# A change to a kernel

A Trainium2 kernel in raw Bass. Each change is traced through the code before it is run; then its result is given, and at the end why.

## The kernel

This version passes the check below. Parts that the changes do not touch are left out, as marked.

~~~python
from contextlib import ExitStack
import concourse.bass as bass
from concourse import mybir
F32 = mybir.dt.float32
BF16 = mybir.dt.bfloat16
ALU = mybir.AluOpType
ACT = mybir.ActivationFunctionType
AX_X = mybir.AxisListType.X
P = 128
EPS = 1e-5
PRIME = 32
PARTS = 3
Q_BLOCKS = (0, 0, 0, 1, 1, 2)
K_BLOCKS = (0, 1, 2, 0, 1, 0)
def gated_xattn_expert_ffn(nc, x, ctx_512, g_xattn, g_ffn, Wq, bq, Wk, bk, Wv, bv, Wo, bo,
                           w1, w3, w2, out):
    B, LQ, D = x.shape
    LKV, C = ctx_512.shape[1:]
    H = 16
    DK = D // H
    E, _, F = w1.shape
    TOK = LQ // E
    QT, KT, DT = LQ // P, LKV // P, D // P
# ... lines 24 to 26 left out
    HG = H // 4
    SLOT = P // 4
    ROWS = len(Q_BLOCKS) * DK
    MROWS = 2
    ERING = 8
    SCALE = float(DK) ** -0.5
    assert (QT, KT, DT, C, 2 * FR) == (2, 2, 2, P, P) and B % 2 == 0 and E % 2 == 0
    def shift(i, par, d):
        return i + (par + d) // 2, (par + d) % 2
    with ExitStack() as ctx:
        def sb(name, shape, dt=F32):
            return ctx.enter_context(nc.sbuf_tensor(name, shape, dt))
        def sem(name):
            return ctx.enter_context(nc.semaphore(name))
        ident = sb("ident", [P, P])
# ... lines 42 to 45 left out
        wq_sb = sb("wq_sb", [P, DT, 2, P])
        wk_sb = sb("wk_sb", [P, 2, P])
        wv_sb = sb("wv_sb", [P, D])
        wo_sb = sb("wo_sb", [P, DT, D])
        bq_sb = sb("bq_sb", [P, 2])
        bk_sb = sb("bk_sb", [P, 2])
# ... lines 52 to 54 left out
        bias_out = sb("bias_out", [P, D])
        gates = sb("gates", [P, 2])
        tanh_g = sb("tanh_g", [P, 2])
        x_in = sb("x_in", [P, QT, D])
        ctx_in = sb("ctx_in", [P, KT, C])
        bn1 = sb("bn1", [P, QT, 6])
        mv1 = sb("mv1", [P, QT, 2])
        ln1 = sb("ln1", [P, QT])
        rstd1 = sb("rstd1", [P, QT])
        xn = sb("xn", [P, QT, D])
        xT = sb("xT", [P, DT, LQ])
        cT = sb("cT", [P, LKV])
        q_parts = sb("q_parts", [P, PARTS, 2 * LQ], BF16)
        k_parts = sb("k_parts", [P, PARTS, 2 * LKV], BF16)
        q_rest = sb("q_rest", [P, 2 * LQ])
        k_rest = sb("k_rest", [P, 2 * LKV])
        q_st = sb("q_st", [P, 2, H * LQ], BF16)
        k_st = sb("k_st", [P, 2, H * LKV], BF16)
        v_sb = sb("v_sb", [P, 2, KT, H, SLOT])
        negmax = sb("negmax", [P, 2, QT, H // 2])
        mrow = sb("mrow", [H // 2, 2, MROWS, LQ], BF16)
        probs = sb("probs", [P, ERING, KT * LQ])
        u_sb = sb("u_sb", [P, HG, LQ])
        rden = sb("rden", [P, QT, H])
        attn = sb("attn", [P, QT, D])
        aT = sb("aT", [P, DT, LQ])
        x_res = sb("x_res", [P, QT, D])
        x1 = sb("x1", [P, QT, D])
        bn2 = sb("bn2", [P, QT, 6])
# ... lines 84 to 89 stand in the diff
        w13 = sb("w13", [P, 2, DT, 2 * F])
        w2_sb = sb("w2_sb", [P, 2, FT, D])
        x1_e = sb("x1_e", [P, 2, 2, D])
        silu = sb("silu", [P, 2, B * TOK])
        hid = sb("hid", [P, 2, FT, B * TOK])
        fin = sb("fin", [P, 2, 2, D])
        psum = ctx.enter_context(nc.psum_tensor("psum", [P, 8, 512], F32))
        sT_ps = [psum[:, i, :].rearrange("p (t q) -> p t q", t=KT) for i in (0, 1)]
        max_ps = [psum[:, i, :].rearrange("p (h k) -> p h k", h=2) for i in (2, 3)]
        u_ps = [psum[:, i, :] for i in (4, 5)]
        bank_a, bank_b = psum[:, 6, :], psum[:, 7, :]
# ... lines 101 to 105 left out
        perm_done = sem("perm_done")
# ... lines 107 to 109 left out
        bias_done = sem("bias_done")
# ... lines 111 to 113 left out
        ctx_loaded = sem("ctx_loaded")
        res_loaded = sem("res_loaded")
        bn1_done = sem("bn1_done")
# ... lines 117 to 122 stand in the diff
        cT_done = sem("cT_done")
        cT_ready = sem("cT_ready")
        q_done = sem("q_done")
        k_done = sem("k_done")
        v_done = sem("v_done")
        q_high = sem("q_high")
        k_high = sem("k_high")
        q_rest_done = sem("q_rest_done")
        k_rest_done = sem("k_rest_done")
        mid_done = sem("mid_done")
        q_parts_done = sem("q_parts_done")
        k_parts_done = sem("k_parts_done")
        v_ready = sem("v_ready")
        q_laid = [sem(f"q_laid{i}") for i in range(2)]
        k_laid = [sem(f"k_laid{i}") for i in range(2)]
# ... lines 138 to 141 left out
        m_parts = sem("m_parts")
        m_laid = [sem(f"m_laid{i}") for i in range(2)]
        sT_done = sem("sT_done")
        exp_done = sem("exp_done")
        pv_done = sem("pv_done")
        u_copied = sem("u_copied")
        uT_done = sem("uT_done")
        rden_done = sem("rden_done")
        attn_ready = sem("attn_ready")
        aT_done = sem("aT_done")
        aT_ready = sem("aT_ready")
        wo_done = sem("wo_done")
        res_ready = sem("res_ready")
        x1_ready = sem("x1_ready")
        x1_stored = sem("x1_stored")
        bn2_done = sem("bn2_done")
# ... lines 158 to 163 stand in the diff
        w13_in = [sem(f"w13_in{i}") for i in range(2)]
        w2_in = [sem(f"w2_in{i}") for i in range(2)]
        x1e_in = [sem(f"x1e_in{i}") for i in range(2)]
# ... lines 167 to 177 left out
        LAID = 16 * len(Q_BLOCKS)
        def settle(eng):
            eng.sem_inc(settled, 1)
        block = ctx.enter_context(nc.Block())
        @block.sync
        def _(sp):
            for s in primed:
                sp.sem_inc(s, PRIME)
            def load_rows(b):
                sp.wait_ge(xn_ready, PRIME + b)
                settle(sp)
                sp.dma_start(x_in[:], x[bass.ds(b, 1)].rearrange("a (t p) d -> p (a t) d", p=P))\
                    .then_inc(x_loaded, 16)
                sp.wait_ge(cT_done, PRIME + b)
                settle(sp)
                sp.dma_start(ctx_in[:], ctx_512[bass.ds(b, 1)].rearrange("a (t p) d -> p (a t) d", p=P))\
                    .then_inc(ctx_loaded, 16)
            def lay_out(i, par, st, blocks, parts, ready, laid):
                b = 2 * i + par
                sp.wait_ge(ready, PRIME + b + 1)
                settle(sp)
                sp.wait_ge(sT_done, PRIME + H * b - H)
# ... lines 200 to 202 left out
            def lay_k(i, par):
                lay_out(i, par, k_st, K_BLOCKS, k_parts, k_parts_done, k_laid)
            def lay_q(i, par):
                lay_out(i, par, q_st, Q_BLOCKS, q_parts, q_parts_done, q_laid)
            def lay_max(i, par, half):
                b = 2 * i + par
                sp.wait_ge(m_parts, 2 * b + half + 1)
                for r in range(MROWS):
                    sp.dma_start(q_st[ROWS + r:ROWS + r + 1, par, half * (H // 2) * LQ:(half + 1) * (H // 2) * LQ],
                                 mrow[:, half, r, :]).then_inc(m_laid[half], 16)
            def load_weights(e, par):
                for t, (w, c0) in enumerate(((w1, 0), (w3, FM * P))):
# ... lines 215 to 218 left out
                    sp.dma_start(w13[:, par, :, c1:c1 + FR], src[:, :, FM * P:F]).then_inc(w13_in[par], 16)
            def load_down(e, par):
                src = w2[bass.ds(e, 1)]
# ... lines 222 to 229 left out
            def store_out(e, par):
                sp.wait_ge(fin_done, PRIME + e + 1)
# ... lines 232 to 236 left out
            for dst, src in ((wq_nat[:], Wq.rearrange("(k p) n -> p k n", p=P)),
# ... lines 238 to 245 left out
                             (gates[:, 1:2], g_ffn.partition_broadcast(P))):
                sp.dma_start(dst, src, allow_slow_non_contiguous=True).then_inc(weights_in, 16)
            load_rows(1)
# ... lines 249 to 283 stand in the diff
            with sp.Fori(0, E // 2 - 1) as i:
                for par in range(2):
                    e = 2 * i + par
                    sp.wait_ge(gu_done, FT * (e + 1))
                    settle(sp)
                    load_weights(e + 2, par)
                    sp.wait_ge(down_done, PRIME + e + 1)
# ... lines 291 to 296 left out
            for par in range(2):
                sp.wait_ge(out_stored[par], PRIME + 32 * (E // 2))
        @block.gpsimd
        def _(pool):
            pool.memset(ident[:], 0.0).then_inc(ident_zero, 1)
# ... lines 302 to 304 left out
            pool.affine_select(out=ident[:], in_=ident[:], compare_op=ALU.not_equal, fill=1.0, base=0,
                               pattern=[[-1, P]], channel_multiplier=1).then_inc(consts_ready, 1)
# ... lines 307 to 360 stand in the diff
            act.activation(tanh_g[:], gates[:], ACT.Tanh).then_inc(tanh_done, 1)
            act.wait_ge(consts_ready, N_CONSTS)
            act.preload_act_table_set("natural_log_exp_and_others")
            def inv_std(b, mv, ln, rstd, stats_done, ln_done, rstd_done):
                act.wait_ge(stats_done, b + 1)
                act.activation(ln[:], mv[:, :, 1], ACT.Ln, bias=eps[:, 0:1]).then_inc(ln_done, 1)
                act.wait_ge(ln_done, b + 1)
                act.activation(rstd[:], ln[:], ACT.Exp, scale=-0.5).then_inc(rstd_done, 1)
            def inv_std1(b):
                inv_std(b, mv1, ln1, rstd1, stats1_done, ln1_done, rstd1_done)
            def inv_std2(b):
                inv_std(b, mv2, ln2, rstd2, stats2_done, ln2_done, rstd2_done)
# ... lines 373 to 379 stand in the diff
                act.activation(cT[:], bank_b[:, 0:LKV], ACT.Copy).then_inc(cT_ready, 1)
            def high(b, bank, bias, parts, done, high_done):
                act.wait_ge(done, PRIME + b + 1)
                for g in range(2):
                    last = act.activation(parts[:, 0, g * LQ:(g + 1) * LQ], bank[:, g * LQ:(g + 1) * LQ],
# ... lines 385 to 452 stand in the diff
                    act.wait_ge(hid_done, PRIME + FT * e + m - 1)
                    rows = P if m < FM else FR
                    act.activation(silu[0:rows, m % 2, :], psum[0:rows, m, 0:B * TOK], ACT.Silu)\
                       .then_inc(silu_done, 1)
            gates_of(0)
            with act.Fori(0, E // 2 - 1) as i:
# ... lines 459 to 462 left out
        def _(dve):
            def stats(b, src, bn, mv, bn_done, stats_done):
                for t in range(QT):
                    last = dve.bn_stats(bn[:, t, :], src[:, t, :])
                last.then_inc(bn_done, 1)
                dve.wait_ge(bn_done, b + 1)
                settle(dve)
                for t in range(QT):
                    last = dve.bn_aggr(mv[:, t, :], bn[:, t, :])
                last.then_inc(stats_done, 1)
            def stats1(b):
                dve.wait_ge(x_loaded, 16 * (b + 1))
                dve.wait_ge(xn_ready, PRIME + b)
                stats(b, x_in, bn1, mv1, bn1_done, stats1_done)
            def rest(b, bank, bias, parts, left, high_done, parts_done, rest_done):
                dve.wait_ge(high_done, b + 1)
                dve.wait_ge(parts_done, PRIME + b)
                for g in range(2):
                    cols = slice(g * LQ, (g + 1) * LQ)
                    last = dve.scalar_tensor_tensor(out=left[:, cols], in0=bank[:, cols], scalar=bias[:, g:g + 1],
# ... lines 483 to 491 stand in the diff
                if u % 8 == 0:
                    dve.wait_ge(mT_done, PRIME + 2 * b + half - 1)
                dve.tensor_reduce(negmax[:, half, t, 2 * pair:2 * pair + 2], max_ps[u % 2], AX_X, ALU.max,
                                  negate=True).then_inc(max_done, 1)
            def max_parts(b, half):
                bank = (bank_b, bank_a)[half]
                dve.wait_ge(mT_done, PRIME + 2 * b + half + 1)
                dve.wait_ge(m_laid[half], PRIME + 16 * MROWS * b)
                dve.tensor_copy(mrow[:, half, 0, :], bank[0:H // 2, 0:LQ]).then_inc(m_high, 1)
                dve.wait_ge(m_high, 2 * b + half + 1)
                dve.tensor_tensor(mrow[:, half, 1, :], bank[0:H // 2, 0:LQ], mrow[:, half, 0, :], ALU.subtract)\
                   .then_inc(m_parts, 1)
            dve.memset(v_sb[:].rearrange("p a t h c -> p (a t h c)"), 0.0).then_inc(pads_zero, 1)
# ... lines 505 to 507 left out
            dve.memset(v_sb[:, :, :, :, DK:DK + 1].rearrange("p a t h c -> p (a t h) c"), 1.0).then_inc(pads_zero, 1)
            stats1(0)
            dve.wait_ge(weights_in, 16 * N_WEIGHTS)
            for g in range(2):
                for k in range(DT):
                    dve.tensor_copy(wq_sb[:, k, g, :].rearrange("p (d h) -> p d h", d=DK),
                                    wq_nat[:, k, :].rearrange("p (h g d) -> p g d h", g=2, d=DK)[:, g])
                last = dve.tensor_copy(wk_sb[:, g, :].rearrange("p (d h) -> p d h", d=DK),
                                       wk_nat[:].rearrange("p (h g d) -> p g d h", g=2, d=DK)[:, g])
            last.then_inc(perm_done, 1)
            dve.wait_ge(consts_ready, N_CONSTS)
# ... lines 519 to 582 stand in the diff
                    if m == 0:
                        dve.wait_ge(down_done, PRIME + e - 1)
                    if m < FM:
                        dve.tensor_tensor(hid[:, par, m, :], silu[:, m % 2, :], psum[:, m, B * TOK:2 * B * TOK],
                                          ALU.mult).then_inc(hid_done, 1)
                    else:
                        dve.tensor_tensor(hid[0:FR, par, m, :], silu[0:FR, m % 2, :], psum[FR:P, m, 0:B * TOK],
                                          ALU.mult).then_inc(hid_done, 1)
            def finish(e, i, par):
# ... lines 592 to 594 left out
                dve.scalar_tensor_tensor(out=fin[:, par].rearrange("p n d -> p (n d)"), in0=down_ps[par],
                                         scalar=tanh_g[:, 1:2], in1=x1_e[:, par].rearrange("p n d -> p (n d)"),
                                         op0=ALU.mult, op1=ALU.add).then_inc(fin_done, 1)
# ... lines 598 to 607 left out
        def _(pe):
            pe.wait_ge(consts_ready, N_CONSTS)
            def transpose_ctx(b):
                pe.wait_ge(ctx_loaded, 16 * (b + 1))
# ... lines 612 to 640 stand in the diff
                last.then_inc(v_done, 1)
            def score_max(i, par, u):
                b = 2 * i + par
                half, pair, t = u // 8, u % 8 // 2, u % 2
                if u == 0:
                    pe.wait_ge(q_laid[par], LAID * (i + 1))
                    pe.wait_ge(k_laid[par], LAID * (i + 1))
                pe.wait_ge(max_done, PRIME + 16 * b + u - 1)
                for n in range(2):
                    h = half * (H // 2) + 2 * pair + n
                    last = pe.matmul(max_ps[u % 2][:, n, :], q_st[0:ROWS, par, h * LQ + t * P:h * LQ + (t + 1) * P],
                                     k_st[0:ROWS, par, h * LKV:(h + 1) * LKV], start=True, stop=True)
                last.then_inc(max_scores, 1)
            def transpose_max(b, half):
                pe.wait_ge(max_done, PRIME + 16 * b + 8 * (half + 1))
                for t in range(QT):
# ... lines 657 to 675 stand in the diff
            last.then_inc(bvo_done, 1)
# ... lines 677 to 690 stand in the diff
                        pe.wait_ge(m_laid[h // 8], PRIME + 16 * MROWS * (b + 1))
                    pe.wait_ge(exp_done, PRIME + H * b + h - 1)
                    for t in range(KT):
                        last = pe.matmul(sT_ps[h % 2][:, t, :],
# ... lines 695 to 803 stand in the diff
                tok = x2T[:].rearrange("p k (b q) -> p k b q", b=B)[:, :, :, bass.ds(e * TOK, TOK)]
                for m in range(FT):
                    pe.wait_ge(hid_done, PRIME + FT * e + m + 1 - FT)
                    for n in range(2 if m < FM else 1):
                        c = n * FM * P + m * P if m < FM else 2 * FM * P
                        for k in range(DT):
# ... lines 810 to 851 left out
~~~

## The check

Each version is built for the chip and then run in the instruction-level simulator with its race detector on. The run must end, and the outputs must be finite and agree with the reference within bounds. A version can fail by a data race, a semaphore race, a deadlock, NaN or inf, wrong values, a read of memory that it has not written, or a refusal by the build. The simulator fills memory that was never written with NaN and refuses most reads of bytes that still belong to an earlier tile. The race detector takes semaphore waits and drains, with what follows from them, as order. Queue order serves between TensorE's matmuls and transposes, except in the row-tile case below; on another engine it does not order a compute instruction's write after an earlier compute instruction's read, whatever the distance. It also counts as data races, when nothing orders them, two engines on one PSUM bank and 32-partition quadrant, reads included; two matmuls from different row tiles of one tiling mode into one bank and quadrant; and two Pool instructions in which different Q7 cores both read or both write the same 16 partitions, the cores being counted from each operand's start partition. A wait on an engine's compute instruction covers its earlier compute instructions. Most reads of SBUF or PSUM bytes last written under another tensor's name are refused, padding included.

## Change 1, to the kernel above

~~~diff
--- before.py
+++ after.py
@@ -84,6 +84,8 @@
         mv2 = sb("mv2", [P, QT, 2])
         ln2 = sb("ln2", [P, QT])
         rstd2 = sb("rstd2", [P, QT])
+        shift1 = sb("shift1", [P, QT])
+        shift2 = sb("shift2", [P, QT])
         x2n = sb("x2n", [P, QT, D])
         x2T = sb("x2T", [P, DT, B * LQ])
         x1_dram = nc.dram_tensor("x1_dram", (B, LQ, D), F32, kind="Internal").ap()
@@ -117,6 +119,7 @@
         stats1_done = sem("stats1_done")
         ln1_done = sem("ln1_done")
         rstd1_done = sem("rstd1_done")
+        shift1_done = sem("shift1_done")
         xn_ready = sem("xn_ready")
         xT_done = sem("xT_done")
         xT_ready = sem("xT_ready")
@@ -158,6 +161,7 @@
         stats2_done = sem("stats2_done")
         ln2_done = sem("ln2_done")
         rstd2_done = sem("rstd2_done")
+        shift2_done = sem("shift2_done")
         x2n_ready = sem("x2n_ready")
         x2T_done = sem("x2T_done")
         x2T_ready = sem("x2T_ready")
@@ -249,35 +253,39 @@
             lay_k(0, 0)
             lay_q(0, 0)
             lay_k(0, 1)
+            load_rows(2)
+            lay_max(0, 0, 0)
             lay_q(0, 1)
-            lay_max(0, 0, 0)
-            lay_max(0, 0, 1)
             for e in range(2):
                 load_weights(e, e)
                 load_down(e, e)
-            def step(i, par, project, maxima):
-                b = 2 * i + par
-                if project:
-                    load_rows(b + 2)
-                sp.dma_start(x_res[:], x[bass.ds(b, 1)].rearrange("a (t p) d -> p (a t) d", p=P))\
-                    .then_inc(res_loaded, 16)
-                if project:
-                    lay_k(i + 1, par)
-                if maxima:
-                    lay_max(*shift(i, par, 1), 0)
-                if project:
-                    lay_q(i + 1, par)
-                if maxima:
-                    lay_max(*shift(i, par, 1), 1)
+            def store_x1(b):
                 sp.wait_ge(x1_ready, b + 1)
                 settle(sp)
                 sp.dma_start(x1_dram[bass.ds(b, 1)].rearrange("a (t p) d -> p (a t) d", p=P), x1[:])\
                     .then_inc(x1_stored, 16)
-            with sp.Fori(0, B // 2 - 1) as i:
-                step(i, 0, True, True)
+            def step(i, par, project, maxima, tail=True, load=True):
+                b = 2 * i + par
+                lay_max(i, par, 1)
+                if maxima:
+                    lay_max(*shift(i, par, 1), 0)
+                if tail:
+                    store_x1(b - 1)
+                sp.dma_start(x_res[:], x[bass.ds(b, 1)].rearrange("a (t p) d -> p (a t) d", p=P))\
+                    .then_inc(res_loaded, 16)
+                if load:
+                    load_rows(b + 3)
+                if project:
+                    lay_k(i + 1, par)
+                    lay_q(i + 1, par)
+            step(0, 0, True, True, tail=False)
+            with sp.Fori(0, B // 2 - 2) as i:
                 step(i, 1, True, True)
-            step(B // 2 - 1, 0, False, True)
-            step(B // 2 - 1, 1, False, False)
+                step(i + 1, 0, True, True)
+            step(B // 2 - 2, 1, True, True, load=False)
+            step(B // 2 - 1, 0, False, True, load=False)
+            step(B // 2 - 1, 1, False, False, load=False)
+            store_x1(B - 1)
             sp.wait_ge(x1_stored, PRIME + 16 * B)
             for e in range(2):
                 load_x1(e, e)
@@ -307,54 +315,63 @@
             pool.wait_ge(consts_ready, N_CONSTS)
             pool.memset(k_st[ROWS:ROWS + MROWS, :, :].bitcast(mybir.dt.uint32), 0x3F803F80).then_inc(pads_done, 1)
             pool.wait_ge(pads_done, 1)
+            def norm(src, mv, rstd, moved, moved_done, count, dst):
+                pool.tensor_tensor(moved[:], mv[:, :, 0], rstd[:], ALU.mult).then_inc(moved_done, 1)
+                pool.wait_ge(moved_done, 2 * count - 1)
+                settle(pool)
+                pool.tensor_scalar(moved[:], moved[:], -1.0, 0.0, ALU.mult, ALU.add).then_inc(moved_done, 1)
+                pool.wait_ge(moved_done, 2 * count)
+                settle(pool)
+                for t in range(QT):
+                    last = pool.tensor_scalar(dst[:, t, :], src[:, t, :], rstd[:, t:t + 1], moved[:, t:t + 1],
+                                              ALU.mult, ALU.add)
+                return last
             def norm1(b):
                 pool.wait_ge(rstd1_done, b + 1)
                 pool.wait_ge(xT_done, PRIME + b)
                 settle(pool)
-                for t in range(QT):
-                    last = pool.tensor_scalar(xn[:, t, :], x_in[:, t, :], mv1[:, t, 0:1], rstd1[:, t:t + 1],
-                                              ALU.subtract, ALU.mult)
-                last.then_inc(xn_ready, 1)
+                norm(x_in, mv1, rstd1, shift1, shift1_done, b + 1, xn).then_inc(xn_ready, 1)
+            def norm2(b):
+                pool.wait_ge(rstd2_done, b + 1)
+                pool.wait_ge(x2T_done, PRIME + b)
+                settle(pool)
+                norm(x1, mv2, rstd2, shift2, shift2_done, b + 1, x2n).then_inc(x2n_ready, 1)
             def cut(n, b, parts, rest, rest_done, parts_done):
                 pool.wait_ge(rest_done, b + 1)
                 settle(pool)
-                pool.tensor_scalar(parts[:, 1, :], rest[:], 1.0, None, ALU.mult).then_inc(mid_done, 1)
+                pool.tensor_scalar(parts[:, 1, :], rest[:], 1.0, 0.0, ALU.mult, ALU.add).then_inc(mid_done, 1)
                 pool.wait_ge(mid_done, 2 * b + n + 1)
+                settle(pool)
                 pool.tensor_tensor(parts[:, 2, :], rest[:], parts[:, 1, :], ALU.subtract).then_inc(parts_done, 1)
-            def cut_both(b):
-                cut(0, b, q_parts, q_rest, q_rest_done, q_parts_done)
-                cut(1, b, k_parts, k_rest, k_rest_done, k_parts_done)
-            norm1(0)
-            cut_both(0)
-            norm1(1)
-            pool.wait_ge(q_laid[0], LAID)
-            pool.wait_ge(k_laid[0], LAID)
-            cut_both(1)
-            def step(i, par, project):
-                b = 2 * i + par
+            def cut_k(b):
+                cut(0, b, k_parts, k_rest, k_rest_done, k_parts_done)
+            def cut_q(b):
+                cut(1, b, q_parts, q_rest, q_rest_done, q_parts_done)
+            for b in range(2):
+                norm1(b)
+                cut_k(b)
+                cut_q(b)
+            def step(b, project, tail=True):
                 if project:
                     norm1(b + 2)
-                pool.wait_ge(res_loaded, 16 * (b + 1))
-                pool.wait_ge(bias_done, 1)
-                pool.tensor_tensor(x_res[:], x_res[:], bias_out[:].unsqueeze(1).to_broadcast([P, QT, D]), ALU.add)\
-                    .then_inc(res_ready, 1)
-                if project:
-                    ip, pp = shift(i, par, 1)
-                    pool.wait_ge(q_laid[pp], LAID * (ip + 1))
-                    pool.wait_ge(k_laid[pp], LAID * (ip + 1))
-                    cut_both(b + 2)
-                pool.wait_ge(rstd2_done, b + 1)
-                pool.wait_ge(x2T_done, PRIME + b)
-                settle(pool)
-                for t in range(QT):
-                    last = pool.tensor_scalar(x2n[:, t, :], x1[:, t, :], mv2[:, t, 0:1], rstd2[:, t:t + 1],
-                                              ALU.subtract, ALU.mult)
-                last.then_inc(x2n_ready, 1)
-            with pool.Fori(0, B // 2 - 1) as i:
-                step(i, 0, True)
-                step(i, 1, True)
-            step(B // 2 - 1, 0, False)
-            step(B // 2 - 1, 1, False)
+                    cut_k(b + 2)
+                if tail:
+                    pool.wait_ge(res_loaded, 16 * b)
+                    pool.wait_ge(bias_done, 1)
+                    pool.tensor_tensor(x_res[:], x_res[:], bias_out[:].unsqueeze(1).to_broadcast([P, QT, D]),
+                                       ALU.add).then_inc(res_ready, 1)
+                if project:
+                    cut_q(b + 2)
+                if tail:
+                    norm2(b - 1)
+            step(0, True, tail=False)
+            with pool.Fori(0, B // 2 - 2) as i:
+                step(2 * i + 1, True)
+                step(2 * i + 2, True)
+            step(B - 3, True)
+            step(B - 2, False)
+            step(B - 1, False)
+            step(B, False)
         @block.scalar
         def _(act):
             act.wait_ge(weights_in, 16 * N_WEIGHTS)
@@ -373,7 +390,7 @@
             def copy_xT(b):
                 act.wait_ge(xT_done, PRIME + b + 1)
                 act.wait_ge(q_done, PRIME + b)
-                act.activation(xT[:].rearrange("p k q -> p (k q)"), bank_a, ACT.Copy).then_inc(xT_ready, 1)
+                act.activation(xT[:].rearrange("p k q -> p (k q)"), bank_b, ACT.Copy).then_inc(xT_ready, 1)
             def copy_cT(b):
                 act.wait_ge(cT_done, PRIME + b + 1)
                 act.wait_ge(v_done, PRIME + b)
@@ -385,68 +402,78 @@
                                           ACT.Identity, bias=bias[:, g:g + 1])
                 last.then_inc(high_done, 1)
             def high_q(b):
-                high(b, bank_b, bq_sb, q_parts, q_done, q_high)
+                high(b, bank_a, bq_sb, q_parts, q_done, q_high)
             def high_k(b):
-                high(b, bank_a, bk_sb, k_parts, k_done, k_high)
+                high(b, bank_b, bk_sb, k_parts, k_done, k_high)
             def copy_v(b, par):
                 act.wait_ge(v_done, PRIME + b + 1)
                 act.activation(v_sb[:, par, :, :, 0:DK],
                                bank_a.rearrange("p (t h d) -> p t h d", t=KT, h=H), ACT.Copy).then_inc(v_ready, 1)
             for b in range(2):
+                copy_cT(b)
+                if b == 1:
+                    act.wait_ge(k_laid[0], LAID)
+                high_k(b)
                 inv_std1(b)
-                copy_cT(b)
                 copy_xT(b)
                 if b == 1:
                     act.wait_ge(q_laid[0], LAID)
-                    act.wait_ge(k_laid[0], LAID)
                 high_q(b)
-                high_k(b)
                 copy_v(b, b)
-            def step(i, par, project):
+            def copy_u(b, n):
+                act.wait_ge(pv_done, PRIME + HG * b + 2 * n + 2)
+                act.wait_ge(uT_done, PRIME + QT * b)
+                act.activation(u_sb[:, 2 * n:2 * n + 2, :].rearrange("p g q -> p (g q)"), u_ps[n],
+                               ACT.Copy).then_inc(u_copied, 1)
+            def copy_aT(b):
+                act.wait_ge(aT_done, PRIME + b + 1)
+                act.wait_ge(wo_done, PRIME + b)
+                act.activation(aT[:].rearrange("p k q -> p (k q)"), bank_b, ACT.Copy).then_inc(aT_ready, 1)
+            def copy_x2T(b):
+                act.wait_ge(x2T_done, PRIME + b + 1)
+                act.activation(x2T[:, :, bass.ds(b * LQ, LQ)], bank_b.rearrange("p (k q) -> p k q", k=DT),
+                               ACT.Copy).then_inc(x2T_ready, 1)
+            def step(i, par, project, tail=True):
                 b = 2 * i + par
                 ip, pp = shift(i, par, 1)
-                def exp(h):
+                for h in range(H):
                     act.wait_ge(sT_done, PRIME + H * b + h + 1)
                     if h % 4 == 0:
                         act.wait_ge(pv_done, PRIME + HG * b + h // 4 - 1)
                     act.activation(probs[:, h % ERING, :], sT_ps[h % 2].rearrange("p t q -> p (t q)"), ACT.Exp,
                                    scale=SCALE).then_inc(exp_done, 1)
-                def copy_u(n):
-                    act.wait_ge(pv_done, PRIME + HG * b + 2 * n + 2)
-                    act.wait_ge(uT_done, PRIME + QT * b)
-                    act.activation(u_sb[:, 2 * n:2 * n + 2, :].rearrange("p g q -> p (g q)"), u_ps[n],
-                                   ACT.Copy).then_inc(u_copied, 1)
-                for h in range(H):
-                    exp(h)
+                    if project and h == 0:
+                        inv_std1(b + 2)
                     if project and h == 1:
-                        inv_std1(b + 2)
-                    if project and h == 2:
                         copy_cT(b + 2)
-                    if project and h == 5:
+                    if project and h == 4:
+                        act.wait_ge(k_laid[pp], LAID * (ip + 1))
+                        high_k(b + 2)
+                    if project and h == 6:
                         copy_xT(b + 2)
-                    if project and h == 8:
+                    if project and h == 9:
                         act.wait_ge(q_laid[pp], LAID * (ip + 1))
                         high_q(b + 2)
-                    if project and h == 9:
-                        act.wait_ge(k_laid[pp], LAID * (ip + 1))
-                        high_k(b + 2)
-                    if h == 10:
-                        copy_u(0)
-                copy_u(1)
+                    if tail and h == 11:
+                        copy_aT(b - 1)
+                    if h == 12:
+                        copy_u(b, 0)
+                copy_u(b, 1)
                 if project:
                     copy_v(b + 2, par)
-                act.wait_ge(aT_done, PRIME + b + 1)
-                act.wait_ge(wo_done, PRIME + b)
-                act.activation(aT[:].rearrange("p k q -> p (k q)"), bank_b, ACT.Copy).then_inc(aT_ready, 1)
-                inv_std2(b)
-                act.wait_ge(x2T_done, PRIME + b + 1)
-                act.activation(x2T[:, :, bass.ds(b * LQ, LQ)], bank_b.rearrange("p (k q) -> p k q", k=DT),
-                               ACT.Copy).then_inc(x2T_ready, 1)
-            with act.Fori(0, B // 2 - 1) as i:
-                step(i, 0, True)
+                if tail:
+                    inv_std2(b - 1)
+                    copy_x2T(b - 1)
+            step(0, 0, True, tail=False)
+            with act.Fori(0, B // 2 - 2) as i:
                 step(i, 1, True)
+                step(i + 1, 0, True)
+            step(B // 2 - 2, 1, True)
             step(B // 2 - 1, 0, False)
             step(B // 2 - 1, 1, False)
+            copy_aT(B - 1)
+            inv_std2(B - 1)
+            copy_x2T(B - 1)
             def gates_of(e):
                 for m in range(FT):
                     act.wait_ge(gu_done, FT * e + m + 1)
@@ -483,9 +510,9 @@
                                                     in1=parts[:, 0, cols], op0=ALU.add, op1=ALU.subtract)
                 last.then_inc(rest_done, 1)
             def rest_q(b):
-                rest(b, bank_b, bq_sb, q_parts, q_rest, q_high, q_parts_done, q_rest_done)
+                rest(b, bank_a, bq_sb, q_parts, q_rest, q_high, q_parts_done, q_rest_done)
             def rest_k(b):
-                rest(b, bank_a, bk_sb, k_parts, k_rest, k_high, k_parts_done, k_rest_done)
+                rest(b, bank_b, bk_sb, k_parts, k_rest, k_high, k_parts_done, k_rest_done)
             def row_max(b, u):
                 half, pair, t = u // 8, u % 8 // 2, u % 2
                 dve.wait_ge(max_scores, 16 * b + u + 1)
@@ -519,64 +546,69 @@
             for k in range(DT):
                 last = dve.tensor_scalar(bv_wide[:, k, :], ones[:], bv_col[:, k:k + 1], None, ALU.mult)
             last.then_inc(bvw_done, 1)
-            rest_q(0)
             rest_k(0)
             stats1(1)
+            rest_q(0)
+            rest_k(1)
             rest_q(1)
-            rest_k(1)
             for u in range(16):
                 row_max(0, u)
-                if u % 8 == 7:
-                    max_parts(0, u // 8)
+                if u == 7:
+                    max_parts(0, 0)
             dve.wait_ge(bvo_done, 1)
             dve.tensor_tensor(bias_out[:], u_ps[0][:, 0:D], bo_row[:], ALU.add).then_inc(bvw_done, 1)
             dve.wait_ge(bvw_done, 2)
             dve.wait_ge(tanh_done, 1)
             dve.tensor_scalar(bias_out[:], bias_out[:], tanh_g[:, 0:1], None, ALU.mult).then_inc(bias_done, 1)
-            def step(i, par, project, maxima):
-                b = 2 * i + par
-                def divide(t):
-                    bank = (bank_b, bank_a)[t].rearrange("p (h c) -> p h c", h=H)
-                    dve.wait_ge(uT_done, PRIME + QT * b + t + 1)
-                    dve.reciprocal(rden[:, t, :], bank[:, :, DK]).then_inc(rden_done, 1)
-                    dve.wait_ge(rden_done, QT * b + t + 1)
-                    if t == 0:
-                        dve.wait_ge(aT_done, PRIME + b)
-                    dve.tensor_tensor(attn[:, t, :].rearrange("p (h d) -> p h d", h=H), bank[:, :, 0:DK],
-                                      rden[:, t, :].unsqueeze(2).to_broadcast([P, H, DK]), ALU.mult)\
-                       .then_inc(attn_ready, 1)
-                def residual():
-                    dve.wait_ge(wo_done, PRIME + b + 1)
-                    dve.wait_ge(res_ready, b + 1)
-                    dve.wait_ge(x1_stored, PRIME + 16 * b)
-                    dve.wait_ge(x2n_ready, PRIME + b)
-                    dve.scalar_tensor_tensor(out=x1[:].rearrange("p t d -> p (t d)"), in0=bank_a,
-                                             scalar=tanh_g[:, 0:1], in1=x_res[:].rearrange("p t d -> p (t d)"),
-                                             op0=ALU.mult, op1=ALU.add).then_inc(x1_ready, 1)
-                    dve.wait_ge(x1_ready, b + 1)
-                    stats(b, x1, bn2, mv2, bn2_done, stats2_done)
+            def divide(b, t):
+                bank = bank_a.rearrange("p (h c) -> p h c", h=H)
+                dve.wait_ge(uT_done, PRIME + QT * b + t + 1)
+                dve.reciprocal(rden[:, t, :], bank[:, :, DK]).then_inc(rden_done, 1)
+                dve.wait_ge(rden_done, QT * b + t + 1)
+                if t == 0:
+                    dve.wait_ge(aT_done, PRIME + b)
+                dve.tensor_tensor(attn[:, t, :].rearrange("p (h d) -> p h d", h=H), bank[:, :, 0:DK],
+                                  rden[:, t, :].unsqueeze(2).to_broadcast([P, H, DK]), ALU.mult)\
+                   .then_inc(attn_ready, 1)
+            def residual(b):
+                dve.wait_ge(wo_done, PRIME + b + 1)
+                dve.wait_ge(res_ready, b + 1)
+                dve.wait_ge(x1_stored, PRIME + 16 * b)
+                dve.wait_ge(x2n_ready, PRIME + b)
+                dve.scalar_tensor_tensor(out=x1[:].rearrange("p t d -> p (t d)"), in0=bank_a,
+                                         scalar=tanh_g[:, 0:1], in1=x_res[:].rearrange("p t d -> p (t d)"),
+                                         op0=ALU.mult, op1=ALU.add).then_inc(x1_ready, 1)
+                dve.wait_ge(x1_ready, b + 1)
+                stats(b, x1, bn2, mv2, bn2_done, stats2_done)
+            def step(b, project, maxima, tail=True):
+                max_parts(b, 1)
                 if project:
                     stats1(b + 2)
-                    rest_q(b + 2)
+                if tail:
+                    divide(b - 1, 0)
+                if project:
                     rest_k(b + 2)
+                if tail:
+                    divide(b - 1, 1)
                 for u in range(16):
                     if maxima:
                         row_max(b + 1, u)
-                        if u == 7:
-                            max_parts(b + 1, 0)
-                    if u == 7:
-                        divide(0)
-                    if u == 8:
-                        divide(1)
-                    if u == 10:
-                        residual()
-                if maxima:
-                    max_parts(b + 1, 1)
-            with dve.Fori(0, B // 2 - 1) as i:
-                step(i, 0, True, True)
-                step(i, 1, True, True)
-            step(B // 2 - 1, 0, False, True)
-            step(B // 2 - 1, 1, False, False)
+                    if project and u == 4:
+                        rest_q(b + 2)
+                    if maxima and u == 7:
+                        max_parts(b + 1, 0)
+                    if tail and u == 8:
+                        residual(b - 1)
+            step(0, True, True, tail=False)
+            with dve.Fori(0, B // 2 - 2) as i:
+                step(2 * i + 1, True, True)
+                step(2 * i + 2, True, True)
+            step(B - 3, True, True)
+            step(B - 2, False, True)
+            step(B - 1, False, False)
+            divide(B - 1, 0)
+            divide(B - 1, 1)
+            residual(B - 1)
             def hidden(e, par):
                 for m in range(FT):
                     dve.wait_ge(silu_done, FT * e + m + 1)
@@ -612,29 +644,27 @@
                 for t in range(KT):
                     last = pe.transpose(bank_b[:, t * P:(t + 1) * P], ctx_in[:, t, :], ident[:])
                 last.then_inc(cT_done, 1)
+            def project_k(b):
+                pe.wait_ge(cT_ready, b + 1)
+                for g in range(2):
+                    last = pe.matmul(bank_b[:, g * LKV:(g + 1) * LKV], wk_sb[:, g, :], cT[:], start=True, stop=True)
+                last.then_inc(k_done, 1)
             def transpose_x(b):
                 pe.wait_ge(xn_ready, PRIME + b + 1)
+                pe.wait_ge(k_rest_done, b + 1)
                 for k in range(DT):
                     for t in range(QT):
-                        last = pe.transpose(bank_a[:, k * LQ + t * P:k * LQ + (t + 1) * P],
+                        last = pe.transpose(bank_b[:, k * LQ + t * P:k * LQ + (t + 1) * P],
                                             xn[:, t, k * P:(k + 1) * P], ident[:])
                 last.then_inc(xT_done, 1)
-            def project_q(b):
+            def project_q(b, g):
                 pe.wait_ge(xT_ready, b + 1)
-                pe.wait_ge(cT_ready, b + 1)
-                for g in range(2):
-                    for k in range(DT):
-                        last = pe.matmul(bank_b[:, g * LQ:(g + 1) * LQ], wq_sb[:, k, g, :], xT[:, k, :],
-                                         start=(k == 0), stop=(k == DT - 1))
-                last.then_inc(q_done, 1)
-            def project_k(b):
-                pe.wait_ge(cT_ready, b + 1)
-                pe.wait_ge(xT_ready, b + 1)
-                for g in range(2):
-                    last = pe.matmul(bank_a[:, g * LKV:(g + 1) * LKV], wk_sb[:, g, :], cT[:], start=True, stop=True)
-                last.then_inc(k_done, 1)
+                for k in range(DT):
+                    last = pe.matmul(bank_a[:, g * LQ:(g + 1) * LQ], wq_sb[:, k, g, :], xT[:, k, :],
+                                     start=(k == 0), stop=(k == DT - 1))
+                if g == 1:
+                    last.then_inc(q_done, 1)
             def project_v(b):
-                pe.wait_ge(k_rest_done, b + 1)
                 for t in range(KT):
                     last = pe.matmul(bank_a[:, t * D:(t + 1) * D], cT[:, t * P:(t + 1) * P], wv_sb[:],
                                      start=True, stop=True)
@@ -657,19 +687,20 @@
                     last = pe.transpose((bank_b, bank_a)[half][0:H // 2, t * P:(t + 1) * P],
                                         negmax[:, half, t, :], ident[:])
                 last.then_inc(mT_done, 1)
-            transpose_ctx(0)
-            transpose_x(0)
-            pe.wait_ge(perm_done, 1)
-            project_q(0)
-            project_k(0)
-            project_v(0)
-            pe.wait_ge(q_rest_done, 1)
-            transpose_ctx(1)
-            pe.wait_ge(v_ready, 1)
-            transpose_x(1)
-            project_q(1)
-            project_k(1)
-            project_v(1)
+            for b in range(2):
+                if b == 1:
+                    pe.wait_ge(xT_ready, 1)
+                transpose_ctx(b)
+                if b == 0:
+                    pe.wait_ge(perm_done, 1)
+                project_k(b)
+                transpose_x(b)
+                if b == 1:
+                    pe.wait_ge(v_ready, 1)
+                project_q(b, 0)
+                project_q(b, 1)
+                pe.wait_ge(q_rest_done, b + 1)
+                project_v(b)
             pe.wait_ge(bvw_done, 1)
             for k in range(DT):
                 last = pe.matmul(u_ps[0][:, 0:D], bv_wide[:, k, :], wo_sb[:, k, :], start=(k == 0), stop=(k == DT - 1))
@@ -677,14 +708,38 @@
             for u in range(16):
                 score_max(0, 0, u)
                 if u == 7:
-                    pe.wait_ge(q_rest_done, 2)
+                    pe.wait_ge(xT_ready, 2)
                     transpose_max(0, 0)
-            pe.wait_ge(v_ready, 2)
-            transpose_max(0, 1)
             pe.wait_ge(pads_done, 1)
             pe.wait_ge(pads_zero, 4)
             pe.wait_ge(bias_done, 1)
-            def step(i, par, project, maxima):
+            def transpose_u(b, t):
+                pe.wait_ge(u_copied, PRIME + 2 * b + 2)
+                for g in range(HG):
+                    last = pe.transpose(bank_a[:, g * P:(g + 1) * P], u_sb[:, g, t * P:(t + 1) * P], ident[:])
+                last.then_inc(uT_done, 1)
+            def transpose_attn(b):
+                pe.wait_ge(attn_ready, QT * b + QT)
+                for k in range(DT):
+                    for t in range(QT):
+                        last = pe.transpose(bank_b[:, k * LQ + t * P:k * LQ + (t + 1) * P],
+                                            attn[:, t, k * P:(k + 1) * P], ident[:])
+                last.then_inc(aT_done, 1)
+            def project_out(b, t):
+                pe.wait_ge(aT_ready, b + 1)
+                for k in range(DT):
+                    last = pe.matmul(bank_a[:, t * D:(t + 1) * D], aT[:, k, t * P:(t + 1) * P],
+                                     wo_sb[:, k, :], start=(k == 0), stop=(k == DT - 1))
+                if t == QT - 1:
+                    last.then_inc(wo_done, 1)
+            def transpose_x2(b):
+                pe.wait_ge(x2n_ready, PRIME + b + 1)
+                for k in range(DT):
+                    for t in range(QT):
+                        last = pe.transpose(bank_b[:, k * LQ + t * P:k * LQ + (t + 1) * P],
+                                            x2n[:, t, k * P:(k + 1) * P], ident[:])
+                last.then_inc(x2T_done, 1)
+            def step(i, par, project, maxima, tail=True, projected=True):
                 b = 2 * i + par
                 def score(h):
                     if h % 8 == 0:
@@ -695,109 +750,135 @@
                                          k_st[0:ROWS + MROWS, par, h * LKV + t * P:h * LKV + (t + 1) * P],
                                          q_st[0:ROWS + MROWS, par, h * LQ:(h + 1) * LQ], start=True, stop=True)
                     last.then_inc(sT_done, 1)
-                def values(g):
+                def values(g, t):
                     if g == 0:
                         pe.wait_ge(v_ready, b + 1)
                     pe.wait_ge(exp_done, PRIME + H * b + 4 * g + 4)
                     if g % 2 == 0:
                         pe.wait_ge(u_copied, PRIME + 2 * b + g // 2 - 1)
-                    for t in range(KT):
-                        for n in range(4):
-                            h = 4 * g + n
-                            last = pe.matmul(u_ps[g // 2][SLOT * n:SLOT * (n + 1), g % 2 * LQ:(g % 2 + 1) * LQ],
-                                             v_sb[:, par, t, h, :], probs[:, h % ERING, t * LQ:(t + 1) * LQ],
-                                             start=(t == 0), stop=(t == KT - 1))
-                    last.then_inc(pv_done, 1)
+                    for n in range(4):
+                        h = 4 * g + n
+                        last = pe.matmul(u_ps[g // 2][SLOT * n:SLOT * (n + 1), g % 2 * LQ:(g % 2 + 1) * LQ],
+                                         v_sb[:, par, t, h, :], probs[:, h % ERING, t * LQ:(t + 1) * LQ],
+                                         start=(t == 0), stop=(t == KT - 1))
+                    if t == KT - 1:
+                        last.then_inc(pv_done, 1)
                 def maxi(u):
                     if maxima:
                         score_max(*shift(i, par, 1), u)
-                def transpose_u(t):
-                    pe.wait_ge(u_copied, PRIME + 2 * b + 2)
-                    for g in range(HG):
-                        last = pe.transpose((bank_b, bank_a)[t][:, g * P:(g + 1) * P],
-                                            u_sb[:, g, t * P:(t + 1) * P], ident[:])
-                    last.then_inc(uT_done, 1)
+                if projected:
+                    pe.wait_ge(v_ready, b + 2)
+                else:
+                    pe.wait_ge(x1_ready, b - 1)
+                transpose_max(b, 1)
                 score(0)
                 score(1)
                 if project:
-                    pe.wait_ge(x2T_ready, PRIME + b)
                     pe.wait_ge(m_parts, 2 * b + 1)
+                    pe.wait_ge(x2T_ready, PRIME + b - 1)
                     transpose_ctx(b + 2)
-                for h in range(2, 6):
-                    score(h)
-                values(0)
-                if project:
+                score(2)
+                if tail:
                     pe.wait_ge(m_parts, 2 * b + 2)
+                    transpose_u(b - 1, 0)
+                score(3)
+                if project:
+                    project_k(b + 2)
+                score(4)
+                score(5)
+                values(0, 0)
+                if tail:
+                    pe.wait_ge(attn_ready, QT * b - 1)
+                    transpose_u(b - 1, 1)
+                score(6)
+                values(0, 1)
+                if project:
                     transpose_x(b + 2)
-                for h in range(6, 9):
-                    score(h)
-                if project:
-                    project_q(b + 2)
+                score(7)
+                maxi(0)
+                score(8)
+                maxi(1)
+                if project:
+                    if tail:
+                        pe.wait_ge(attn_ready, QT * b)
+                    else:
+                        pe.wait_ge(m_parts, 2 * b + 2)
+                    project_q(b + 2, 0)
+                maxi(2)
                 score(9)
-                values(1)
-                if project:
-                    project_k(b + 2)
-                maxi(0)
-                for h in range(10, 13):
-                    score(h)
-                    maxi(h - 9)
-                score(13)
-                values(2)
+                values(1, 0)
+                maxi(3)
+                score(10)
+                values(1, 1)
                 maxi(4)
-                for h in range(14, 16):
-                    score(h)
-                    maxi(h - 9)
-                values(3)
+                if project:
+                    project_q(b + 2, 1)
+                maxi(5)
+                score(11)
+                maxi(6)
+                if tail:
+                    if project:
+                        pe.wait_ge(xT_ready, b + 3)
+                    else:
+                        pe.wait_ge(x2T_ready, PRIME + b - 1)
+                    transpose_attn(b - 1)
+                score(12)
                 maxi(7)
-                if maxima:
+                if tail:
                     if project:
                         pe.wait_ge(q_rest_done, b + 3)
+                    project_out(b - 1, 0)
+                score(13)
+                if maxima:
+                    if tail:
+                        pe.wait_ge(aT_ready, b)
                     else:
-                        pe.wait_ge(x2T_ready, PRIME + b)
+                        pe.wait_ge(xT_ready, b + 3)
                     transpose_max(b + 1, 0)
-                if project:
+                if tail:
+                    project_out(b - 1, 1)
+                maxi(8)
+                values(2, 0)
+                score(14)
+                maxi(9)
+                values(2, 1)
+                score(15)
+                maxi(10)
+                if project:
+                    if tail:
+                        pe.wait_ge(x1_ready, b)
+                    else:
+                        pe.wait_ge(q_rest_done, b + 3)
                     project_v(b + 2)
-                if maxima:
-                    pe.wait_ge(m_parts, 2 * b + 3)
-                else:
-                    pe.wait_ge(x2T_ready, PRIME + b)
-                transpose_u(0)
-                maxi(8)
-                if project:
-                    pe.wait_ge(v_ready, b + 3)
-                elif maxima:
-                    pe.wait_ge(m_parts, 2 * b + 2)
-                transpose_u(1)
-                maxi(9)
-                pe.wait_ge(attn_ready, QT * b + QT)
-                for k in range(DT):
-                    for t in range(QT):
-                        last = pe.transpose(bank_b[:, k * LQ + t * P:k * LQ + (t + 1) * P],
-                                            attn[:, t, k * P:(k + 1) * P], ident[:])
-                last.then_inc(aT_done, 1)
-                maxi(10)
-                pe.wait_ge(aT_ready, b + 1)
-                for t in range(QT):
-                    for k in range(DT):
-                        last = pe.matmul(bank_a[:, t * D:(t + 1) * D], aT[:, k, t * P:(t + 1) * P],
-                                         wo_sb[:, k, :], start=(k == 0), stop=(k == DT - 1))
-                last.then_inc(wo_done, 1)
-                for u in range(11, 16):
-                    maxi(u)
-                pe.wait_ge(x2n_ready, PRIME + b + 1)
-                for k in range(DT):
-                    for t in range(QT):
-                        last = pe.transpose(bank_b[:, k * LQ + t * P:k * LQ + (t + 1) * P],
-                                            x2n[:, t, k * P:(k + 1) * P], ident[:])
-                last.then_inc(x2T_done, 1)
-                if maxima:
-                    pe.wait_ge(x1_ready, b + 1)
-                    transpose_max(b + 1, 1)
-            with pe.Fori(0, B // 2 - 1) as i:
-                step(i, 0, True, True)
+                maxi(11)
+                values(3, 0)
+                maxi(12)
+                values(3, 1)
+                maxi(13)
+                maxi(14)
+                if tail:
+                    if maxima:
+                        pe.wait_ge(m_parts, 2 * b + 3)
+                    else:
+                        pe.wait_ge(aT_ready, b)
+                    transpose_x2(b - 1)
+                maxi(15)
+            step(0, 0, True, True, tail=False)
+            with pe.Fori(0, B // 2 - 2) as i:
                 step(i, 1, True, True)
+                step(i + 1, 0, True, True)
+            step(B // 2 - 2, 1, True, True)
             step(B // 2 - 1, 0, False, True)
-            step(B // 2 - 1, 1, False, False)
+            step(B // 2 - 1, 1, False, False, projected=False)
+            pe.wait_ge(x1_ready, B - 1)
+            transpose_u(B - 1, 0)
+            pe.wait_ge(attn_ready, QT * B - 1)
+            transpose_u(B - 1, 1)
+            pe.wait_ge(x2T_ready, PRIME + B - 1)
+            transpose_attn(B - 1)
+            for t in range(QT):
+                project_out(B - 1, t)
+            transpose_x2(B - 1)
             pe.wait_ge(x2T_ready, PRIME + B)
             def gate_up(e, i, par):
                 pe.wait_ge(w13_in[par], 64 * (i + 1))
~~~

### Trace

1. The diff, hunk by hunk.
- Buffers: `shift1` and `shift2` [P, QT], 8 bytes per partition each; new semaphores `shift1_done` and `shift2_done`.
- SP: `load_rows(2)` and `lay_max(0,0,0)` move into the prologue. `step` lays maxima first, stores x1 of b-1, loads x_res(b) and rows b+3, then lays k and q of b+2. Step 0 is peeled and the loop runs B//2-2 trips.
- Pool: `norm` computes x*rstd + (-mean*rstd). `cut_k` precedes `cut_q`, and the laid waits leave Pool.
- ACT: banks swap (xT and k in bank_b, q in bank_a); the tail of batch b-1 moves into step b.
- DVE: `rest_k` and `rest_q` swap order; `divide` uses bank_a for both t; `max_parts(b,1)` opens the step; `residual(b-1)` follows u=8.
- PE: project functions split by g or t, a new schedule, and an epilogue for B-1.

2. Trip counts. Peeled step 0, then loop steps 2i+1 and 2i+2 for i=0..B/2-3 give 1..B-4, then B-3, B-2 and B-1. SP loads b+3, the last at b=B-4, which is row B-1. SP lays b+2, the last at B-3. Pool's extra `step(B, False)` covers the residual add and norm2 of B-1. All engines agree. B itself stands on left-out lines.

3. New Pool code. Is `shift1` overwritten while the previous norm still reads it? Pool queue order would not order that write. `norm1(b)` waits `rstd1_done` b+1, which follows `stats1(b)`, which waits `xn_ready` PRIME+b, the end of norm1(b-1). That closes it. For `shift2`, `residual(b)` waits `x2n_ready` PRIME+b before stats2, so the same chain holds. Counts are 2b+1 and 2b+2 with count=b+1. Every byte is written before it is read. Both pointer scalars are fp32 and no operand is PSUM. The algebra equals (x-mean)*rstd.

4. Removed Pool waits on `q_laid` and `k_laid`. Can a cut overwrite parts that a DMA still reads? `cut_k(b+2)` waits `k_rest_done` b+3, from rest_k, which waits `k_high`, from ACT's `high_k` after `act.wait_ge(k_laid[pp], LAID * (ip + 1))`, which is batch b+1. Order follows transitively, and likewise for q. `mid_done` is 2b+1 for k and 2b+2 for q, matching issue order.

5. Prologue. PE b=0: ctx in bank_b, `cT_ready`, k in bank_b, `k_rest_done` 1, x in bank_b, q in bank_a, `q_rest_done` 1, v in bank_a. b=1: `xT_ready` 1 frees bank_b and `v_ready` 1 frees bank_a. DVE's `stats1(1)` needs `load_rows(1)`, which needs norm1(0) only. ACT's high_k(1) waits `k_laid[0]`, supplied by SP's first `lay_k(0,0)`. SP's `load_rows(2)` needs norm1(1) and transpose_ctx(1), neither of which needs a later SP command. `lay_max(0,0,0)` needs `max_parts(0,0)`, which needs only batch 0 laid and `rest_q(1)`. No cycle appears.

6. bank_a through a middle step b. `v_ready` b+2 frees it for transpose_max(b,1). `m_parts` 2b+2 frees it for transpose_u(b-1,0). `attn_ready` 2b-1 says divide 0 is read out, then transpose_u(b-1,1). `attn_ready` 2b frees it for q of b+2, then `q_rest_done` b+3 for project_out, then `x1_ready` b for project_v. `v_ready` b+3 opens the next step. Each reader has a wait.

7. bank_b through the same step. `m_parts` 2b+1 and `x2T_ready` PRIME+b-1 free it for ctx. `cT_ready` b+3 precedes k, `k_rest_done` b+3 precedes x, `xT_ready` b+3 precedes attn, `aT_ready` b precedes transpose_max(b+1,0), and `m_parts` 2b+3 precedes transpose_x2(b-1). Step 0 takes the `else` waits: `m_parts` 2 before q, `xT_ready` 3 before transpose_max, `q_rest_done` 3 before v.

8. Last steps. b=B-2 has no projection: bank_a goes from divide to project_out(B-3), ordered by `attn_ready` inside transpose_attn. bank_b waits `x2T_ready` PRIME+B-3, which is copy_x2T(B-4), and transpose_x2(B-4) had waited for max_parts(B-2,0). b=B-1 waits `x1_ready` B-2, residual(B-3), before transpose_max. The epilogue waits `x1_ready` B-1, then `attn_ready` 2B-1, then `x2T_ready` PRIME+B-1. All close.

9. Does splitting accumulation break a group? The Trainium skill's PSUM page says `first_mm` clears the bits of a whole bank on the quadrants written. `values(0,0)` and `values(0,1)` are separated only by writes to other banks, and `values(1,0)` starts in u_ps[0] after `values(0,1)` ended. project_q and project_out finish both k before changing g or t. No group is cut.

10. Deadlock between PE and ACT. score(6) needs exp(4). high_k then waits project_k, issued after score(3), itself needing copy_cT after exp(1). copy_xT after exp(6) needs transpose_x, issued before score(7). high_q after exp(9) needs project_q(.,1), issued before score(11). copy_aT after exp(11) needs transpose_attn, before score(12). copy_u(b,0) after exp(12) needs `values(1,1)`, already issued. Each producer precedes the score that needs the following exp.

11. Deadlock with DVE. maxi(2) needs row_max(b+1,0), which follows divide(b-1,1), whose transpose comes earlier. `rest_q` after u=4 needs project_q(.,1), which follows maxi(4), and maxi(5) needs only u=3. `residual(b-1)` after u=8 needs project_out(.,1), ahead of maxi(8). project_v waits for it after maxi(10), which needs row_max 8. Progress holds.

12. SP and Pool. Residual(b-1) needs x_res(b-1) and x1 store b-2, both from SP step b-1. x_res(b) is loaded after store_x1(b-1) waits `x1_ready` b, so the old x_res was read. x1 is rewritten only after `x1_stored` PRIME+16b and `x2n_ready` PRIME+b. score(8) needs `lay_max(b,1)`, behind `lay_q(b+1)`, which needs score(15) of b-1 and cut_q(b+1), both from step b-1.

13. Shared DMA semaphores: can a later laying fill an earlier wait? `k_laid[par]` for b+3 needs cut_k(b+3), after high_k(b+3), by which point ACT has passed its wait for b+1. PE's wait for b+1 precedes the scores that `sT_done` demands. For `m_laid[0]`, max_parts(b+1,0) itself waits PRIME+32(b+1). No mixing is found.

14. Other reuse. `copy_v(b+2)` follows copy_u(b,1), hence `pv_done` 4b+4, so v_sb[par] is free. u_sb is rewritten after `uT_done` PRIME+2b. rden and attn are guarded by `uT_done` and `aT_done`. cT is guarded by `v_done` and xT by `q_done`.

15. Weighing. The riskiest access is transpose_u(b-1,1) into bank_a while DVE divides t=0; `pe.wait_ge(attn_ready, QT * b - 1)` closes it. No fault survives in the printed lines. The forecast is that the version will pass, with residual risk in left-out lines and the zero-trip case of the loop if B were 4.

Verdict before the run: it passes the check (chance of passing: 88 in 100).

### Result

The version passed the check.

## Why change 1 passed

A near version failed with a data race:

~~~text
RaceCondition: Single-core race (core 0)
WRITE(v_sb) without proper synchronization with prior op READ(v_sb) which is PE instruction #163, but this WRITE is only synchronized with PE instructions through #160.
Prior Instruction I-2605 :  PE Matmult wait:S[exp_done]>=48 out=[dt.float32@psum_set+2816:[[4096, 32], [1, 256]]] in=[dt.float32@probs_set+2048:[[4096, 128], [1, 256]], dt.float32@v_sb_set+384:[[2048, 128], [1, 32]]] start_tensor_calc=True stop_tensor_calc=False tile_size=(128, 32) tile_position=(0, 0) 
[cut]
~~~

From that version to this one:

~~~diff
--- before.py
+++ after.py
@@ -459,7 +459,7 @@
                     if h == 12:
                         copy_u(b, 0)
+                copy_u(b, 1)
                 if project:
                     copy_v(b + 2, par)
-                copy_u(b, 1)
                 if tail:
                     inv_std2(b - 1)
~~~

The likeliest break was `copy_v(b + 2, par)` overwriting the half of `v_sb` that PE still reads for batch b. ACT's own wait in it, `act.wait_ge(v_done, PRIME + b + 1)` called with b + 2, no longer covers every reader, because the change issues `project_v(b + 2)` after `values(2, 1)` but before `values(3, 0)`. In the kernel before the change, `project_v` came after `values(3)`.

What keeps it right is `copy_u(b, 1)` ahead of `copy_v`: it waits `pv_done` for PRIME + HG * b + 4, set by the last matmul of `values(3, 1)`.

The near version placed `copy_u(b, 1)` after `copy_v`. The earlier `copy_u(b, 0)` and the exp at h = 12 wait only for PRIME + HG * b + 2.

The message names the reader: `exp_done` 48 = 32 + 4 * 3 + 4, so b = 0 and g = 3; psum 2816 = 5 * 512 + 256, `u_ps[1]`; `v_sb` 384 = 12 * 32, h = 12, t = 0. "Through #160" is likely the last `project_v` matmul: `maxi(11)` adds two, then #163 is the first of `values(3, 0)`. The cut message does not show the writer; `copy_v(2)` is likely.

The rule comes from the check: a wait on an engine's compute instruction covers its earlier compute instructions, not later ones.

On a chip. No chip run of this version is shown, and a pass in the simulator leaves that open.

The trace in hindsight. The forecast was right. Step 14 decided it: "`copy_v(b+2)` follows copy_u(b,1), hence `pv_done` 4b+4, so v_sb[par] is free" is the very order that the near version lost. It did not note that `project_v` now precedes `values(3, 0)`, which makes that order indispensable. Step 1 is false in one detail: `lay_max(0, 0, 0)` was already in SP's prologue and only moved ahead of `lay_q(0, 1)`, while `lay_max(0, 0, 1)` left the prologue for `step`. Step 5's "norm1(0) only" holds for the x half of `load_rows(1)`, which is all that `stats1(1)` needs; its ctx half also waits `cT_done`. Neither touches the verdict.

Step 15 named `transpose_u(b-1,1)` against divide as riskiest; its `attn_ready` line does close that access.

The pass settles the doubts on deadlock and bank order in steps 6 to 13 for the B that was run. The zero-trip loop at B = 4 is settled only if that was the B. Step 2's value of B rested on left-out lines.

To carry over. When a schedule change moves a producer ahead of the last readers of a buffer, check whether the producer's semaphore still covers those readers; if not, find the other wait, issued earlier on the writing engine, that does.
